# A change to a kernel

A Trainium2 kernel in raw Bass. Each change is traced through the code before it is run; then its result is given, and at the end why.

## The inputs

From the reference program:

~~~python
kernel_name = 'mk_adj_preln_d2_adj_r2_9ce8bd'
~~~

The reference program's inputs, by name, type and shape:

~~~text
x: float32 [2048, 512]
adj: float32 [2048, 2048]
L1_gnn_adj_scaling_factor: float32 []
L1_gnn_weight: float32 [512, 512]
L1_gnn_wgt_alpha: float32 []
L1_gnn_act_alpha: float32 []
L1_gnn_act_alpha2: float32 []
~~~

## The kernel

This version passes the check below. Parts that the changes do not touch are left out, as marked.

~~~python
from contextlib import ExitStack
import concourse.bass as bass
from concourse import mybir
ALU = mybir.AluOpType
ACT = mybir.ActivationFunctionType
AX_X = mybir.AxisListType.X
F32 = mybir.dt.float32
F32R = mybir.dt.float32r
BF16 = mybir.dt.bfloat16
P = 128
GROUP = 4
RING = 2
STAGE = 4
LN_EPS = 1e-5
ACT_LEVELS = 15.0
WGT_LEVELS = 7.0
ROUND = 12582912.0
FREE = 1
X_AFTER = 1
TINY = 2.0 ** -100
def chain_plans(starts):
    plans = {"act": {}, "dve": {}, "pe": {}}
    for j, s in enumerate(starts):
        for eng, parts in (("dve", ((s, 0), (s + 2, 1), (s + 4, 2), (s + 7, 3))),
                           ("act", ((s + 1, 0), (s + 3, 1), (s + 5, 2), (s + 6, 3))),
                           ("pe", ((s + 3, 2), (s + 4, 3)))):
            for k, part in parts:
                plans[eng].setdefault(k, []).append((j, part))
    return plans
def wait_for(eng, sem, value):
    if isinstance(value, int) and value <= 0:
        return
    eng.wait_ge(sem, value)
# ... lines 34 to 40 left out
):
    N, D = x.shape
    NB = N // P
    NG = NB // GROUP
    DC = D // P
    GC = GROUP * P
    STEPS = NG * NB
    assert N % (P * GROUP) == 0 and D == 512 and NB == NG * GROUP and DC == GROUP
    u_dram = nc.dram_tensor("u_scratch", [N, D], F32).ap()
    x1_dram = nc.dram_tensor("x1_scratch", [N, D], F32).ap()
    adj_rows = adj.rearrange("(k p) n -> p k n", p=P)
    x_rows = x.rearrange("(k p) d -> p k d", p=P)
# ... lines 53 to 55 left out
    w_rows = weight.rearrange("(c p) n -> p c n", p=P)
    plans = chain_plans([1, 3, 5, 8])
    last_plans = chain_plans([1, 3, 5, 7])
    LINKS_LAYERNORM = 6
    LINKS_CHAINS = 7 * GROUP
    with ExitStack() as ctx:
        def sb(name, shape, dt, where=ctx):
            return where.enter_context(nc.sbuf_tensor(name, shape, dt))
        def pb(name, shape, dt):
            return ctx.enter_context(nc.psum_tensor(name, shape, dt))
        def sem(name):
            return ctx.enter_context(nc.semaphore(name))
        adjT = sb("adjT", [P, NB, N], F32)
        with ExitStack() as left:
            vec = sb("vec", [P, NB, D], F32, left)
# ... lines 71 to 80 left out
        dinv = sb("dinv", [P, NB], F32)
        stats = sb("stats", [P, GROUP, 6], F32)
        mv = sb("mv", [P, GROUP, 2], F32)
        var_ = sb("var_", [P, NB], F32)
        root = sb("root", [P, NB], F32)
        rs = sb("rs", [P, NB], F32)
        newton = sb("newton", [P, NB], F32)
        nbias = sb("nbias", [P, GROUP], F32)
        wst = sb("wst", [P, 2 * DC + 2], F32)
        rowpart = sb("rowpart", [P, NG, NB], F32)
        colpart = sb("colpart", [P, NG * NB], F32)
        rowsum = sb("rowsum", [P, NB], F32)
        colsum = sb("colsum", [P, NB], F32)
        deg = sb("deg", [P, NB], F32)
        with ExitStack() as early:
            a_stage = sb("a_stage", [P, STAGE, GROUP, GC], F32, early)
            ident32 = sb("ident32", [P, P], F32, early)
        halves = sb("halves", [P, 4 * RING, D], F32R)
        hi, lo, vhi, vlo = (halves[:, i * RING:(i + 1) * RING, :] for i in range(4))
        hi_wide, lo_wide = (halves[:, i * 2 * RING:(i + 1) * 2 * RING, :] for i in range(2))
        rows = sb("rows", [P, GROUP, D], F32)
        h2q = sb("h2q", [P, D], BF16)
        h2qT = sb("h2qT", [P, DC, P], BF16)
        with ExitStack() as first:
            b_stage = sb("b_stage", [P, STAGE, GC], F32, first)
            w_sb = sb("w_sb", [P, DC, D], F32, first)
        sq = sb("sq", [P, NB, D], BF16)
        acc = pb("acc", [P, GROUP, D], F32)
        bank = [pb(f"bank{i}", [P, GC], F32) for i in range(GROUP)]
        sup = bank[0]
        t16 = bank[1][:, :].bitcast(BF16)
        vhi32 = vhi.bitcast(F32)
        def step(phase, q, k):
            return phase * STEPS + q * NB + k
        def slots(phase, q, k):
            n = step(phase, q, k)
            if phase < 2:
                return hi[:, k % RING, :], lo[:, k % RING, :], n - RING + 1
            free = n - 2 * RING + 1
            if isinstance(q, int):
                free = max(free, min(n - RING + 1, 2 * STEPS))
            return hi_wide[:, k % (2 * RING), :], lo_wide[:, k % (2 * RING), :], free
        params_loaded = sem("params_loaded")
        w_loaded = sem("w_loaded")
        x_loaded = sem("x_loaded")
        a_loaded = [sem(f"a_loaded{i}") for i in range(STAGE)]
        ident_made = sem("ident_made")
        ident_zeroed = sem("ident_zeroed")
        ones_made = sem("ones_made")
        a_rowsummed = sem("a_rowsummed")
        bank_filled = [sem(f"bank_filled{i}") for i in range(GROUP)]
        bank_drained = [sem(f"bank_drained{i}") for i in range(GROUP)]
# ... lines 133 to 135 left out
        var_made = sem("var_made")
        root_made = sem("root_made")
        norm_made = sem("norm_made")
        h_made = sem("h_made")
        dinv_made = sem("dinv_made")
        g_made = sem("g_made")
        wq_made = sem("wq_made")
        link_sem = sem("link_sem")
        b_loaded = [sem(f"b_loaded{i}") for i in range(STAGE)]
        b_formed = sem("b_formed")
        hi_made = sem("hi_made")
        lo_made = sem("lo_made")
        vhi_made = sem("vhi_made")
        vlo_made = sem("vlo_made")
        steps_done = sem("steps_done")
# ... lines 151 to 165 left out
        sq_widened_act = sem("sq_widened_act")
        sq_widened_dve = sem("sq_widened_dve")
        sq_made = sem("sq_made")
        root_degree, root_weights, root_block = NG + 1, NG + 2, NG + 3
        block = ctx.enter_context(nc.Block())
        @block.sync
        def _(sp):
            sp.sem_inc(u_stored, FREE * 16)
            def load_adj(rg):
                for cg in range(NG):
                    piece = rg * NG + cg
                    wait_for(sp, bank_filled[GROUP - 1], piece - STAGE + 1)
                    wait_for(sp, a_rowsummed, piece - STAGE + 1)
                    sp.dma_start(a_stage[:, cg, :, :],
                                 adj_rows[:, bass.ds(rg * GROUP, GROUP), cg * GC:(cg + 1) * GC]
                                 ).then_inc(a_loaded[cg], 16)
                    if cg == X_AFTER:
                        if not isinstance(rg, int):
                            sp.wait_ge(x_loaded, 16 * rg)
                        sp.dma_start(vec[:, bass.ds(rg * GROUP, GROUP), :],
                                     x_rows[:, bass.ds(rg * GROUP, GROUP), :]).then_inc(x_loaded, 16)
            load_adj(0)
            with sp.Fori(1, NG) as rg:
                load_adj(rg)
            sp.wait_ge(bank_filled[GROUP - 1], NG * NG)
            sp.wait_ge(a_rowsummed, NG * NG)
            def load_b(q):
                for k in range(NB):
                    wait_for(sp, hi_made, step(0, q, k) - STAGE + 1)
                    wait_for(sp, lo_made, step(0, q, k) - STAGE + 1)
                    sp.dma_start(b_stage[:, k % STAGE, :],
                                 adj_rows[:, k, bass.ds(q * GC, GC)]).then_inc(b_loaded[k % STAGE], 16)
                    if k == 7 and not (isinstance(q, int) and q == 0):
                        store_u(q - 1)
            def store_u(q):
                sp.wait_ge(u_made, GROUP * (q + 1))
                sp.dma_start(u_rows[:, bass.ds(q * GROUP, GROUP), :], rows[:, :, :]).then_inc(u_stored, 16)
            load_b(0)
            sp.dma_start(w_sb[:, :, :], w_rows).then_inc(w_loaded, 16)
            with sp.Fori(1, NG) as q:
                load_b(q)
            for g in range(NG - 1):
                sp.wait_ge(vlo_made, step(0, NG - 1, GROUP * (g + 1)))
                sp.wait_ge(vhi_made, step(0, NG - 1, GROUP * (g + 1)))
                if g == 0:
                    sp.wait_ge(u_stored, 16 * (FREE + NG - 1))
# ... lines 212 to 251 left out
        def _(pool):
            nc.gpsimd.memset(ident32[:, :], 0.0).then_inc(ident_zeroed, 1)
            nc.gpsimd.memset(ident16[:, :], 0.0).then_inc(ident_zeroed, 1)
            nc.gpsimd.memset(ones[:, :], 1.0).then_inc(ones_made, 1)
            pool.wait_ge(ident_zeroed, 2)
            for m in (ident32, ident16):
                nc.gpsimd.affine_select(out=m[:, :], in_=m[:, :], compare_op=ALU.not_equal, fill=1.0,
                                        base=0, pattern=[[-1, P]], channel_multiplier=1
                                        ).then_inc(ident_made, 1)
            def split_low(phase, q):
                for k in range(NB):
                    n = step(phase, q, k)
                    pool.wait_ge(vhi_made, n + 1)
                    wait_for(pool, steps_done, n - RING + 1)
                    nc.gpsimd.tensor_tensor(vlo[:, k % RING, :], vec[:, k, :], vhi32[:, k % RING, :],
                                            ALU.subtract).then_inc(vlo_made, 1)
            for phase in range(2):
                split_low(phase, 0)
                with pool.Fori(1, NG) as q:
                    split_low(phase, q)
            pool.wait_ge(lo_made, 2 * STEPS)
            for k in range(NB):
                hi_slot, lo_slot, free = slots(2, 0, k)
                pool.wait_ge(hi_made, step(2, 0, k) + 1)
                pool.wait_ge(steps_done, free)
                nc.gpsimd.tensor_tensor(lo_slot, adjT[:, k, 0:GC], hi_slot.bitcast(F32), ALU.subtract
                                        ).then_inc(lo_made, 1)
        @block.scalar
        def _(act):
            act.sem_inc(h2qT_made, FREE)
            act.sem_inc(sup_made, FREE)
            act.dma_start(par[:, :], params[:, :]).then_inc(params_loaded, 16)
            def take_root(count, width):
                act.wait_ge(var_made, count)
                nc.scalar.activation(root[:, 0:width], var_[:, 0:width], ACT.Sqrt).then_inc(root_made, 1)
            def phase0(rg):
                for cg in range(NG):
                    for kk in range(GROUP):
                        kb = cg * GROUP + kk
                        act.wait_ge(bank_filled[kk], rg * NG + cg + 1)
                        nc.scalar.activation(adjT[:, kb, bass.ds(rg * GC, GC)], bank[kk][:, :], ACT.Copy,
                                             accum_out=colpart[:, bass.ds(rg * NB + kb, 1)]
                                             ).then_inc(bank_drained[kk], 1)
                    if cg == X_AFTER:
                        take_root(rg + 1, GROUP)
                    elif cg == X_AFTER + 1:
                        act.wait_ge(norm_made, rg + 1)
                        for j in range(GROUP):
                            tile = vec[:, bass.ds(rg * GROUP + j, 1), :]
                            nc.scalar.activation(tile, tile, ACT.Relu, bias=nbias[:, j:j + 1],
                                                 scale=rs[:, j:j + 1]).then_inc(h_made, 1)
            phase0(0)
            with act.Fori(1, NG) as rg:
                phase0(rg)
            take_root(root_degree, NB)
            act.wait_ge(dinv_made, 1)
            def split_high(phase, q, k):
                n = step(phase, q, k)
                hi_slot, _, free = slots(phase, q, k)
                static = isinstance(q, int)
                if phase == 0 and static:
                    nc.scalar.activation(vec[:, k, :], vec[:, k, :], ACT.Copy, scale=dinv[:, k:k + 1]
                                         ).then_inc(g_made, 1)
                wait_for(act, steps_done, free)
                if phase < 2:
                    if phase == 0 and static:
                        act.wait_ge(g_made, k + 1)
                    if phase == 1 and static and k % GROUP == 0:
                        act.wait_ge(u_loaded[k // GROUP], 16)
                    nc.scalar.activation(vhi[:, k % RING, :], vec[:, k, :], ACT.Copy).then_inc(vhi_made, 1)
                if phase == 0:
                    act.wait_ge(b_formed, n + 1)
                    piece = b_stage[:, k % STAGE, :]
                else:
                    piece = adjT[:, k, bass.ds(q * GC, GC)]
                nc.scalar.activation(hi_slot, piece, ACT.Copy).then_inc(hi_made, 1)
            def weight_sums(k):
                if k < DC:
                    if k == 0:
                        act.wait_ge(w_loaded, 16)
                    wait_for(act, w_stat, k)
                    nc.scalar.activation(bank[3][:, :], w_sb[:, k, :], ACT.Copy,
                                         accum_out=wst[:, k:k + 1]).then_inc(w_stat, 1)
                elif 6 <= k < 6 + DC:
                    if k == 6:
                        act.wait_ge(w_mean, 1)
                    act.wait_ge(w_stat, DC + k - 6)
                    nc.scalar.activation(bank[3][:, :], w_sb[:, k - 6, :], ACT.Square,
                                         bias=wst[:, 2 * DC:2 * DC + 1],
                                         accum_out=wst[:, DC + k - 6:DC + k - 5]).then_inc(w_stat, 1)
                elif k == 11:
                    take_root(root_weights, 1)
# ... lines 344 to 348 left out
            def chain(g, j, part):
                i = g * GROUP + j
                if part == 0:
                    take_root(root_block + i, 1)
                elif part == 1:
                    act.wait_ge(norm_made, NG + 1 + i)
                    act.wait_ge(x1_stored[j], 16 * (g + 1))
                    nc.scalar.activation(rows[:, j, :], rows[:, j, :], ACT.Relu, bias=nbias[:, 0:1],
                                         scale=rs[:, 0:1]).then_inc(h2_made, 1)
                elif part == 2:
                    act.wait_ge(h2qT_ready, i + FREE + 1)
                    act.wait_ge(sup_ready, i + FREE)
                    nc.scalar.activation(h2qT[:, :, :], t16[:, 0:D].rearrange("p (c r) -> p c r", c=DC),
                                         ACT.Copy).then_inc(h2qT_made, 1)
                else:
                    act.wait_ge(sup_ready, i + FREE + 1)
                    nc.scalar.activation(rows[:, j, :], sup[:, :], ACT.Relu, scale=delta[:, 2:3]
                                         ).then_inc(sup_made, 1)
            def group(phase, q, plan, g=None):
                for k in range(NB):
                    if phase == 2 and isinstance(q, int) and k < NB // 2:
                        widen(k)
                    split_high(phase, q, k)
                    if phase == 1 and isinstance(q, int):
                        weight_sums(k)
                    for j, part in plan.get(k, ()):
                        chain(g, j, part)
            group(0, 0, {})
            with act.Fori(1, NG) as q:
                group(0, q, {})
            group(1, 0, {})
# ... lines 380 to 385 left out
        def _(dve):
            links = [0, 0]
            rounds = [0]
            def link(ins):
                links[1] += 1
                ins.then_inc(link_sem, 1)
                dve.wait_ge(link_sem, rounds[0] + links[0] + links[1])
            def links_close(times, per=None):
                assert per is None or links[1] == per, links
                links[0] += links[1] * times
                links[1] = 0
                rounds[0] = 0
            def rsqrt(width, requests):
                v, y, a = var_[:, 0:width], rs[:, 0:width], newton[:, 0:width]
                dve.wait_ge(root_made, requests)
                link(nc.vector.reciprocal(y, root[:, 0:width]))
                if width == 1:
                    link(nc.vector.scalar_tensor_tensor(out=a, in0=y, scalar=v, in1=y,
                                                        op0=ALU.mult, op1=ALU.mult))
                else:
                    link(nc.vector.tensor_tensor(a, y, v, ALU.mult))
                    link(nc.vector.tensor_tensor(a, a, y, ALU.mult))
                link(nc.vector.tensor_scalar(a, a, -0.5, 1.5, ALU.mult, ALU.add))
                link(nc.vector.tensor_tensor(y, y, a, ALU.mult))
# ... lines 410 to 416 left out
            link(nc.vector.tensor_tensor(kappa[:, :], kappa[:, :], delta[:, 3:4], ALU.mult))
            link(nc.vector.tensor_scalar(levels[:, :], ipar[:, 2:4], ACT_LEVELS, None, ALU.mult))
            links_close(1)
            def layernorm(rg):
                dve.wait_ge(x_loaded, 16 * (rg + 1))
                if not isinstance(rg, int):
                    rounds[0] = (rg - 1) * LINKS_LAYERNORM
                    dve.wait_ge(h_made, GROUP * rg)
                for j in range(GROUP):
                    nc.vector.bn_stats(out=stats[:, j, :], in_=vec[:, bass.ds(rg * GROUP + j, 1), :]
                                       .rearrange("p a d -> p (a d)"))
                dve.drain()
                for j in range(GROUP):
                    ins = nc.vector.bn_aggr(out=mv[:, j, :], in_=stats[:, j, :])
                link(ins)
                nc.vector.tensor_scalar(var_[:, 0:GROUP], mv[:, :, 1], LN_EPS, None, ALU.add
                                        ).then_inc(var_made, 1)
                rsqrt(GROUP, rg + 1)
                nc.vector.scalar_tensor_tensor(out=nbias[:, :], in0=mv[:, :, 0], scalar=-1.0,
                                               in1=rs[:, 0:GROUP],
                                               op0=ALU.mult, op1=ALU.mult).then_inc(norm_made, 1)
            def phase0(rg):
                for cg in range(NG):
                    dve.wait_ge(a_loaded[cg], 16 * (rg + 1))
                    nc.vector.tensor_reduce(out=rowpart[:, cg, bass.ds(rg * GROUP, GROUP)],
                                            in_=a_stage[:, cg, :, :], op=ALU.add, axis=AX_X
                                            ).then_inc(a_rowsummed, 1)
                    if cg == X_AFTER:
                        layernorm(rg)
            phase0(0)
            links_close(1, LINKS_LAYERNORM)
            with dve.Fori(1, NG) as rg:
                phase0(rg)
            links_close(NG - 1, LINKS_LAYERNORM)
            for b in range(GROUP):
                dve.wait_ge(bank_drained[b], NG * NG)
            dve.wait_ge(a_rowsummed, NG * NG)
            link(nc.vector.tensor_reduce(out=rowsum[:, :], in_=rowpart[:, :, :].rearrange("p c b -> p b c"),
                                         op=ALU.add, axis=AX_X))
            link(nc.vector.tensor_reduce(out=colsum[:, :], in_=colpart[:, :].rearrange("p (c b) -> p b c", c=NG),
                                         op=ALU.add, axis=AX_X))
            link(nc.vector.tensor_tensor(deg[:, :], rowsum[:, :], colsum[:, :], ALU.add))
            link(nc.vector.tensor_scalar(deg[:, :], deg[:, :], 0.5, 1.0, ALU.mult, ALU.add))
            nc.vector.tensor_scalar(var_[:, :], deg[:, :], TINY, None, ALU.max).then_inc(var_made, 1)
            rsqrt(NB, root_degree)
            nc.vector.scalar_tensor_tensor(out=dinv[:, :], in0=deg[:, :], scalar=0.0, in1=rs[:, :],
                                           op0=ALU.is_gt, op1=ALU.mult).then_inc(dinv_made, 1)
            links_close(1)
            def weights(k):
                mean, total, wf = wst[:, 2 * DC:2 * DC + 1], wst[:, 2 * DC + 1:2 * DC + 2], w_sb[:, :, :]
                if k == 5:
                    dve.wait_ge(w_total, 1)
                    link(nc.vector.tensor_reduce(out=total, in_=bank[0][:, 0:DC], op=ALU.add, axis=AX_X))
                    nc.vector.tensor_scalar(mean, total, -1.0 / (D * D), None, ALU.mult
                                            ).then_inc(w_mean, 1)
                elif k == 11:
                    dve.wait_ge(w_total, 2)
                    link(nc.vector.tensor_reduce(out=total, in_=bank[0][:, DC:2 * DC], op=ALU.add, axis=AX_X))
                    nc.vector.tensor_scalar(var_[:, 0:1], total, 1.0 / (D * D - 1), None, ALU.mult
                                            ).then_inc(var_made, 1)
                elif k == 12:
                    rsqrt(1, root_weights)
                    link(nc.vector.tensor_scalar(wf, wf, mean, rs[:, 0:1], ALU.add, ALU.mult))
                elif k == 13:
                    link(nc.vector.tensor_scalar(wf, wf, ipar[:, 1:2], 1.0, ALU.mult, ALU.min))
                elif k == 14:
                    link(nc.vector.tensor_scalar(wf, wf, -1.0, WGT_LEVELS, ALU.max, ALU.mult))
                elif k == 15:
                    nc.vector.tensor_scalar(wq[:, :, :], wf, ROUND, -ROUND, ALU.add, ALU.add
                                            ).then_inc(wq_made, 1)
            def form_b(q, k):
                dve.wait_ge(b_loaded[k % STAGE], 16 * (q * (NB // STAGE) + k // STAGE + 1))
                nc.vector.tensor_tensor(b_stage[:, k % STAGE, :], b_stage[:, k % STAGE, :],
                                        adjT[:, k, bass.ds(q * GC, GC)], ALU.add).then_inc(b_formed, 1)
            def split_low(phase, q, k):
                hi_slot, lo_slot, free = slots(phase, q, k)
                piece = b_stage[:, k % STAGE, :] if phase == 0 else adjT[:, k, bass.ds(q * GC, GC)]
                dve.wait_ge(hi_made, step(phase, q, k) + 1)
                wait_for(dve, steps_done, free)
                nc.vector.tensor_tensor(lo_slot, piece, hi_slot.bitcast(F32), ALU.subtract
                                        ).then_inc(lo_made, 1)
# ... lines 498 to 502 left out
            def drain(phase, q):
                for b in range(GROUP):
                    wait_bank(phase, q, b)
                    if phase == 0:
                        if b == 0:
                            dve.wait_ge(u_stored, 16 * (q + FREE))
                        nc.vector.scalar_tensor_tensor(
                            out=rows[:, b:b + 1, :], in0=acc[:, b:b + 1, :], scalar=0.5,
                            in1=vec[:, bass.ds(q * GROUP + b, 1), :],
                            op0=ALU.mult, op1=ALU.add).then_inc(acc_drained, 1)
                    elif phase == 1:
                        dve.wait_ge(xr_loaded[b], 16 * (q + 1))
                        nc.vector.tensor_tensor(rows[:, b, :], rows[:, b, :], acc[:, b, :], ALU.add
                                                ).then_inc(acc_drained, 1)
                    else:
                        dve.wait_ge(x1_loaded[b], 16 * (q + 1))
                        nc.vector.scalar_tensor_tensor(
                            out=rows[:, b, :], in0=acc[:, b, :], scalar=kappa[:, 0:1], in1=rows[:, b, :],
                            op0=ALU.mult, op1=ALU.add).then_inc(acc_drained, 1)
# ... lines 522 to 551 left out
            def group(phase, q, drained, plan, g=None):
                rounds[0] = 0 if isinstance(q, int) or not plan else (q - 1) * LINKS_CHAINS
                for k in range(0, NB, 2):
                    if phase == 0:
                        form_b(q, k)
                        form_b(q, k + 1)
                    own_low = phase < 2 or not isinstance(q, int)
                    if phase == 2 and not own_low:
                        widen(k)
                    if own_low:
                        split_low(phase, q, k)
                    if k == 0 and drained:
                        drain(*drained)
                    for j, part in plan.get(k, ()):
                        chain(g, j, part)
                    if phase == 1 and isinstance(q, int):
                        weights(k)
                    if own_low:
                        split_low(phase, q, k + 1)
                    if phase == 1 and isinstance(q, int):
                        weights(k + 1)
                    if k == 0 and drained and drained[0] == 0:
                        scale_u(drained[1])
                    for j, part in plan.get(k + 1, ()):
                        chain(g, j, part)
            def widen(k):
                if k == 4:
                    dve.wait_ge(vlo_made, 2 * STEPS)
                    dve.wait_ge(vhi_made, 2 * STEPS)
                for b in {4: range(8, 12), 10: (12,), 12: (13,), 14: (14,)}.get(k, ()):
                    widen_block(b)
            def widen_block(b):
                dve.wait_ge(sq_made, b + 1)
                nc.vector.tensor_copy(sq_wide[:, b, :], sq[:, b, :]).then_inc(sq_widened_dve, 1)
            group(0, 0, None, {})
            with dve.Fori(1, NG) as q:
                group(0, q, (0, q - 1), {})
            group(1, 0, (0, NG - 1), {})
# ... lines 590 to 601 left out
        def _(pe):
            pe.sem_inc(h2qT_ready, FREE)
            pe.sem_inc(sup_ready, FREE)
            pe.wait_ge(ones_made, 1)
            pe.wait_ge(ident_made, 2)
            def phase0(rg):
                for cg in range(NG):
                    piece = rg * NG + cg
                    pe.wait_ge(a_loaded[cg], 16 * (rg + 1))
                    for kk in range(GROUP):
                        wait_for(pe, bank_drained[kk], piece)
                        for r in range(GROUP):
                            ins = nc.tensor.transpose(bank[kk][:, r * P:(r + 1) * P],
                                                      a_stage[:, cg, r, kk * P:(kk + 1) * P], ident32[:, :])
                        ins.then_inc(bank_filled[kk], 1)
            phase0(0)
            with pe.Fori(1, NG) as rg:
                phase0(rg)
            def mm_step(phase, q, k):
                n = step(phase, q, k)
                hi_slot, lo_slot, _ = slots(phase, q, k)
                pe.wait_ge(hi_made, n + 1)
                if phase < 2:
                    pe.wait_ge(vhi_made, n + 1)
                    pe.wait_ge(vlo_made, n + 1)
                    moving = vhi[:, k % RING, :]
                else:
                    if isinstance(q, int):
                        if k < NB // 2:
                            pe.wait_ge(sq_widened_act, k + 1)
                        else:
                            pe.wait_ge(sq_widened_dve, k - NB // 2 + 1)
                    moving = sq_wide[:, k, :]
                pe.wait_ge(lo_made, n + 1)
                first, last = k == 0, k == NB - 1
                for b in range(GROUP):
                    hi_b, lo_b = hi_slot[:, b * P:(b + 1) * P], lo_slot[:, b * P:(b + 1) * P]
                    if first:
                        wait_for(pe, acc_drained, GROUP * (phase * NG + q - 1) + b + 1)
                    nc.tensor.matmul(acc[:, b, :], hi_b, moving, start=first, stop=False)
                    if phase < 2:
                        nc.tensor.matmul(acc[:, b, :], hi_b, vlo[:, k % RING, :], start=False, stop=False)
                    ins = nc.tensor.matmul(acc[:, b, :], lo_b, moving, start=False, stop=last)
                    if b == GROUP - 1:
                        ins.then_inc(steps_done, 1)
                    elif last:
                        ins.then_inc(acc_ready, 1)
            def chain(i, part):
                if part == 2:
                    pe.wait_ge(h2q_made, i + 1)
                    pe.wait_ge(h2qT_made, i + FREE)
                    for c in range(DC):
                        ins = nc.tensor.transpose(t16[:, c * P:(c + 1) * P], h2q[:, c * P:(c + 1) * P],
                                                  ident16[:, :])
                    ins.then_inc(h2qT_ready, 1)
                elif part == 3:
                    pe.wait_ge(h2qT_made, i + FREE + 1)
                    pe.wait_ge(sup_made, i + FREE)
                    for c in range(DC):
                        ins = nc.tensor.matmul(sup[:, :], h2qT[:, c, :], wq[:, c, :],
                                               start=c == 0, stop=c == DC - 1)
                    ins.then_inc(sup_ready, 1)
            def group(phase, q, plan, g=None):
                for k in range(NB):
                    mm_step(phase, q, k)
                    if phase == 1 and isinstance(q, int) and k in (3, 9):
                        total_weights(1 + k // 6)
                    for j, part in plan.get(k, ()):
                        chain(g * GROUP + j, part)
            def total_weights(count):
                cols = slice((count - 1) * DC, count * DC)
                pe.wait_ge(w_stat, count * DC)
                nc.tensor.matmul(bank[0][:, cols], ones[:, :], wst[:, cols], start=True, stop=True
                                 ).then_inc(w_total, 1)
            group(0, 0, {})
            with pe.Fori(1, NG) as q:
                group(0, q, {})
            group(1, 0, {})
            pe.wait_ge(wq_made, 1)
            with pe.Fori(1, NG) as q:
                group(1, q, plans["pe"], q - 1)
# ... lines 683 to 685 left out
_OUTS = [((2048, 512), "float32")]
def kernel(**inputs):
# ... lines 688 to 691 left out
    def scalar(name):
        return _np.asarray(inputs[name]).reshape(1, 1)
# ... lines 694 to 699 left out
    for name, a in given.items():
        a = _np.ascontiguousarray(a)
        arrays[f"in_{name}_dram"] = a
        args.append(nc.dram_tensor(f"in_{name}_dram", a.shape, _mybir.dt.from_np(a.dtype), kind="ExternalInput").ap())
    for i, (shape, dtype) in enumerate(_OUTS):
        dt = _mybir.dt.from_np(_np.dtype(dtype))
        args.append(nc.dram_tensor(f"out_{i}_dram", shape, dt, kind="ExternalOutput").ap())
# ... lines 707 to 710 left out
~~~

## The check

Each version is built for the chip and then run in the instruction-level simulator with its race detector on. The run must end, and the outputs must be finite and agree with the reference within bounds. A version can fail by a data race, a semaphore race, a deadlock, NaN or inf, wrong values, a read of memory that it has not written, or a refusal by the build. The simulator fills memory that was never written with NaN and refuses most reads of bytes that still belong to an earlier tile. The race detector takes semaphore waits and drains, with what follows from them, as order. Queue order serves between TensorE's matmuls and transposes, except in the row-tile case below; on another engine it does not order a compute instruction's write after an earlier compute instruction's read, whatever the distance. It also counts as data races, when nothing orders them, two engines on one PSUM bank and 32-partition quadrant, reads included; two matmuls from different row tiles of one tiling mode into one bank and quadrant; and two Pool instructions in which different Q7 cores both read or both write the same 16 partitions, the cores being counted from each operand's start partition. A wait on an engine's compute instruction covers its earlier compute instructions. Most reads of SBUF or PSUM bytes last written under another tensor's name are refused, padding included.

## Change 1, to the kernel above

~~~diff
--- before.py
+++ after.py
@@ -10,13 +10,13 @@
 P = 128
 GROUP = 4
 RING = 2
+A_STAGE = 3
 STAGE = 4
 LN_EPS = 1e-5
 ACT_LEVELS = 15.0
 WGT_LEVELS = 7.0
 ROUND = 12582912.0
 FREE = 1
-X_AFTER = 1
 TINY = 2.0 ** -100
 def chain_plans(starts):
     plans = {"act": {}, "dve": {}, "pe": {}}
@@ -56,7 +56,25 @@
     w_rows = weight.rearrange("(c p) n -> p c n", p=P)
     plans = chain_plans([1, 3, 5, 8])
     last_plans = chain_plans([1, 3, 5, 7])
-    LINKS_LAYERNORM = 6
+    SHELLS = [1, 2, 3, 0]
+    PIECES = []
+    HELD = []
+    for at, t in enumerate(SHELLS):
+        PIECES.append((t, t))
+        for c in SHELLS[at + 1:]:
+            PIECES += [(c, t), (t, c)]
+        HELD.append(len(PIECES) - 1)
+    FIRST_K = [t * GROUP + r for t in SHELLS for r in range(GROUP)]
+    X_BEFORE = {2: 0, 7: 1, 12: 2, 14: 3}
+    OPENING = (
+        [("piece", n) for n in range(4)] + [("norm", 0)] + [("piece", n) for n in range(4, 7)]
+        + [("degree", 0), ("piece", 7), ("step", 0), ("piece", 8), ("step", 1), ("norm", 1),
+           ("piece", 9), ("step", 2), ("piece", 10), ("step", 3), ("piece", 11), ("degree", 1),
+           ("piece", 12), ("step", 4), ("norm", 2), ("piece", 13), ("step", 5), ("step", 6),
+           ("norm", 3), ("piece", 14), ("step", 7), ("degree", 2), ("step", 8), ("piece", 15),
+           ("degree", 3)] + [("step", n) for n in range(9, NB)])
+    ROOTS = [what for what in OPENING if what[0] in ("norm", "degree")]
+    assert len(PIECES) == NG * NG and NG == 4
     LINKS_CHAINS = 7 * GROUP
     with ExitStack() as ctx:
         def sb(name, shape, dt, where=ctx):
@@ -92,12 +110,12 @@
         rowsum = sb("rowsum", [P, NB], F32)
         colsum = sb("colsum", [P, NB], F32)
         deg = sb("deg", [P, NB], F32)
-        with ExitStack() as early:
-            a_stage = sb("a_stage", [P, STAGE, GROUP, GC], F32, early)
-            ident32 = sb("ident32", [P, P], F32, early)
         halves = sb("halves", [P, 4 * RING, D], F32R)
         hi, lo, vhi, vlo = (halves[:, i * RING:(i + 1) * RING, :] for i in range(4))
         hi_wide, lo_wide = (halves[:, i * 2 * RING:(i + 1) * 2 * RING, :] for i in range(2))
+        with ExitStack() as early:
+            a_stage = sb("a_stage", [P, A_STAGE, GROUP, GC], F32, early)
+            ident32 = sb("ident32", [P, P], F32, early)
         rows = sb("rows", [P, GROUP, D], F32)
         h2q = sb("h2q", [P, D], BF16)
         h2qT = sb("h2qT", [P, DC, P], BF16)
@@ -112,6 +130,11 @@
         vhi32 = vhi.bitcast(F32)
         def step(phase, q, k):
             return phase * STEPS + q * NB + k
+        def held(n):
+            r = n % GROUP
+            if n < 2 * GROUP:
+                return adjT[:, r, 0:GC]
+            return a_stage[:, HELD[n // GROUP] % A_STAGE, r, :]
         def slots(phase, q, k):
             n = step(phase, q, k)
             if phase < 2:
@@ -122,8 +145,8 @@
             return hi_wide[:, k % (2 * RING), :], lo_wide[:, k % (2 * RING), :], free
         params_loaded = sem("params_loaded")
         w_loaded = sem("w_loaded")
-        x_loaded = sem("x_loaded")
-        a_loaded = [sem(f"a_loaded{i}") for i in range(STAGE)]
+        x_loaded = [sem(f"x_loaded{i}") for i in range(NG)]
+        a_loaded = [sem(f"a_loaded{i}") for i in range(A_STAGE)]
         ident_made = sem("ident_made")
         ident_zeroed = sem("ident_zeroed")
         ones_made = sem("ones_made")
@@ -166,44 +189,41 @@
         sq_widened_act = sem("sq_widened_act")
         sq_widened_dve = sem("sq_widened_dve")
         sq_made = sem("sq_made")
-        root_degree, root_weights, root_block = NG + 1, NG + 2, NG + 3
+        root_weights = len(ROOTS) + 1
+        root_block = root_weights + 1
         block = ctx.enter_context(nc.Block())
         @block.sync
         def _(sp):
             sp.sem_inc(u_stored, FREE * 16)
-            def load_adj(rg):
-                for cg in range(NG):
-                    piece = rg * NG + cg
-                    wait_for(sp, bank_filled[GROUP - 1], piece - STAGE + 1)
-                    wait_for(sp, a_rowsummed, piece - STAGE + 1)
-                    sp.dma_start(a_stage[:, cg, :, :],
-                                 adj_rows[:, bass.ds(rg * GROUP, GROUP), cg * GC:(cg + 1) * GC]
-                                 ).then_inc(a_loaded[cg], 16)
-                    if cg == X_AFTER:
-                        if not isinstance(rg, int):
-                            sp.wait_ge(x_loaded, 16 * rg)
-                        sp.dma_start(vec[:, bass.ds(rg * GROUP, GROUP), :],
-                                     x_rows[:, bass.ds(rg * GROUP, GROUP), :]).then_inc(x_loaded, 16)
-            load_adj(0)
-            with sp.Fori(1, NG) as rg:
-                load_adj(rg)
-            sp.wait_ge(bank_filled[GROUP - 1], NG * NG)
-            sp.wait_ge(a_rowsummed, NG * NG)
+            for n, (rg, cg) in enumerate(PIECES):
+                if n in X_BEFORE:
+                    group_rows = slice(SHELLS[X_BEFORE[n]] * GROUP, (SHELLS[X_BEFORE[n]] + 1) * GROUP)
+                    sp.dma_start(vec[:, group_rows, :], x_rows[:, group_rows, :]
+                                 ).then_inc(x_loaded[X_BEFORE[n]], 16)
+                before = n - A_STAGE
+                wait_for(sp, bank_filled[GROUP - 1], before + 1)
+                wait_for(sp, a_rowsummed, before + 1)
+                if before in HELD:
+                    sp.wait_ge(b_formed, GROUP * (HELD.index(before) + 1))
+                sp.dma_start(a_stage[:, n % A_STAGE, :, :],
+                             adj_rows[:, rg * GROUP:(rg + 1) * GROUP, cg * GC:(cg + 1) * GC]
+                             ).then_inc(a_loaded[n % A_STAGE], 16)
+            sp.wait_ge(bank_filled[GROUP - 1], len(PIECES) - 1)
+            sp.wait_ge(a_rowsummed, len(PIECES) - 1)
             def load_b(q):
                 for k in range(NB):
-                    wait_for(sp, hi_made, step(0, q, k) - STAGE + 1)
-                    wait_for(sp, lo_made, step(0, q, k) - STAGE + 1)
+                    sp.wait_ge(hi_made, step(0, q, k) - STAGE + 1)
+                    sp.wait_ge(lo_made, step(0, q, k) - STAGE + 1)
                     sp.dma_start(b_stage[:, k % STAGE, :],
                                  adj_rows[:, k, bass.ds(q * GC, GC)]).then_inc(b_loaded[k % STAGE], 16)
-                    if k == 7 and not (isinstance(q, int) and q == 0):
+                    if k == 7:
                         store_u(q - 1)
             def store_u(q):
                 sp.wait_ge(u_made, GROUP * (q + 1))
                 sp.dma_start(u_rows[:, bass.ds(q * GROUP, GROUP), :], rows[:, :, :]).then_inc(u_stored, 16)
-            load_b(0)
-            sp.dma_start(w_sb[:, :, :], w_rows).then_inc(w_loaded, 16)
             with sp.Fori(1, NG) as q:
                 load_b(q)
+            sp.dma_start(w_sb[:, :, :], w_rows).then_inc(w_loaded, 16)
             for g in range(NG - 1):
                 sp.wait_ge(vlo_made, step(0, NG - 1, GROUP * (g + 1)))
                 sp.wait_ge(vhi_made, step(0, NG - 1, GROUP * (g + 1)))
@@ -258,14 +278,34 @@
                 nc.gpsimd.affine_select(out=m[:, :], in_=m[:, :], compare_op=ALU.not_equal, fill=1.0,
                                         base=0, pattern=[[-1, P]], channel_multiplier=1
                                         ).then_inc(ident_made, 1)
+            def split_step(n, s, k):
+                pool.wait_ge(vhi_made, n + 1)
+                wait_for(pool, steps_done, n - RING + 1)
+                nc.gpsimd.tensor_tensor(vlo[:, s % RING, :], vec[:, k, :], vhi32[:, s % RING, :],
+                                        ALU.subtract).then_inc(vlo_made, 1)
             def split_low(phase, q):
                 for k in range(NB):
-                    n = step(phase, q, k)
-                    pool.wait_ge(vhi_made, n + 1)
-                    wait_for(pool, steps_done, n - RING + 1)
-                    nc.gpsimd.tensor_tensor(vlo[:, k % RING, :], vec[:, k, :], vhi32[:, k % RING, :],
-                                            ALU.subtract).then_inc(vlo_made, 1)
-            for phase in range(2):
+                    split_step(step(phase, q, k), k, k)
+            def form_held(shell):
+                piece, t = HELD[shell], SHELLS[shell]
+                pool.wait_ge(a_rowsummed, piece + 1)
+                pool.wait_ge(bank_filled[GROUP - 1], piece + 1)
+                for kk in range(GROUP):
+                    pool.wait_ge(bank_drained[kk], piece if shell < NG - 1 else piece + 1)
+                if shell == 1:
+                    pool.wait_ge(hi_made, GROUP)
+                    pool.wait_ge(lo_made, GROUP)
+                for r in range(GROUP):
+                    nc.gpsimd.tensor_tensor(held(shell * GROUP + r), a_stage[:, piece % A_STAGE, r, :],
+                                            adjT[:, t * GROUP + r, 0:GC], ALU.add).then_inc(b_formed, 1)
+            for what, n in OPENING:
+                if what == "degree":
+                    form_held(n)
+                elif what == "step":
+                    split_step(n, n, FIRST_K[n])
+            with pool.Fori(1, NG) as q:
+                split_low(0, q)
+            for phase in range(1, 2):
                 split_low(phase, 0)
                 with pool.Fori(1, NG) as q:
                     split_low(phase, q)
@@ -284,39 +324,45 @@
             def take_root(count, width):
                 act.wait_ge(var_made, count)
                 nc.scalar.activation(root[:, 0:width], var_[:, 0:width], ACT.Sqrt).then_inc(root_made, 1)
-            def phase0(rg):
-                for cg in range(NG):
-                    for kk in range(GROUP):
-                        kb = cg * GROUP + kk
-                        act.wait_ge(bank_filled[kk], rg * NG + cg + 1)
-                        nc.scalar.activation(adjT[:, kb, bass.ds(rg * GC, GC)], bank[kk][:, :], ACT.Copy,
-                                             accum_out=colpart[:, bass.ds(rg * NB + kb, 1)]
-                                             ).then_inc(bank_drained[kk], 1)
-                    if cg == X_AFTER:
-                        take_root(rg + 1, GROUP)
-                    elif cg == X_AFTER + 1:
-                        act.wait_ge(norm_made, rg + 1)
-                        for j in range(GROUP):
-                            tile = vec[:, bass.ds(rg * GROUP + j, 1), :]
-                            nc.scalar.activation(tile, tile, ACT.Relu, bias=nbias[:, j:j + 1],
-                                                 scale=rs[:, j:j + 1]).then_inc(h_made, 1)
-            phase0(0)
-            with act.Fori(1, NG) as rg:
-                phase0(rg)
-            take_root(root_degree, NB)
-            act.wait_ge(dinv_made, 1)
+            def drain_piece(n):
+                rg, cg = PIECES[n]
+                if n == len(PIECES) - 1:
+                    act.wait_ge(lo_made, 2 * GROUP)
+                for kk in range(GROUP):
+                    kb = cg * GROUP + kk
+                    act.wait_ge(bank_filled[kk], n + 1)
+                    nc.scalar.activation(adjT[:, kb, rg * GC:(rg + 1) * GC], bank[kk][:, :], ACT.Copy,
+                                         accum_out=colpart[:, rg * NB + kb:rg * NB + kb + 1]
+                                         ).then_inc(bank_drained[kk], 1)
+            def normalise(shell):
+                take_root(ROOTS.index(("norm", shell)) + 1, GROUP)
+                act.wait_ge(norm_made, shell + 1)
+                for j in range(GROUP):
+                    tile = vec[:, SHELLS[shell] * GROUP + j, :]
+                    nc.scalar.activation(tile, tile, ACT.Relu, bias=nbias[:, j:j + 1],
+                                         scale=rs[:, j:j + 1]).then_inc(h_made, 1)
+            def split_first(n):
+                wait_for(act, steps_done, n - RING + 1)
+                act.wait_ge(g_made, n + 1)
+                nc.scalar.activation(vhi[:, n % RING, :], vec[:, FIRST_K[n], :], ACT.Copy
+                                     ).then_inc(vhi_made, 1)
+                act.wait_ge(b_formed, n + 1)
+                nc.scalar.activation(hi[:, n % RING, :], held(n), ACT.Copy).then_inc(hi_made, 1)
+            for what, n in OPENING:
+                if what == "piece":
+                    drain_piece(n)
+                elif what == "norm":
+                    normalise(n)
+                elif what == "degree":
+                    take_root(ROOTS.index(("degree", n)) + 1, GROUP)
+                else:
+                    split_first(n)
             def split_high(phase, q, k):
                 n = step(phase, q, k)
                 hi_slot, _, free = slots(phase, q, k)
-                static = isinstance(q, int)
-                if phase == 0 and static:
-                    nc.scalar.activation(vec[:, k, :], vec[:, k, :], ACT.Copy, scale=dinv[:, k:k + 1]
-                                         ).then_inc(g_made, 1)
                 wait_for(act, steps_done, free)
                 if phase < 2:
-                    if phase == 0 and static:
-                        act.wait_ge(g_made, k + 1)
-                    if phase == 1 and static and k % GROUP == 0:
+                    if phase == 1 and isinstance(q, int) and k % GROUP == 0:
                         act.wait_ge(u_loaded[k // GROUP], 16)
                     nc.scalar.activation(vhi[:, k % RING, :], vec[:, k, :], ACT.Copy).then_inc(vhi_made, 1)
                 if phase == 0:
@@ -373,7 +419,6 @@
                         weight_sums(k)
                     for j, part in plan.get(k, ()):
                         chain(g, j, part)
-            group(0, 0, {})
             with act.Fori(1, NG) as q:
                 group(0, q, {})
             group(1, 0, {})
@@ -417,50 +462,54 @@
             link(nc.vector.tensor_tensor(kappa[:, :], kappa[:, :], delta[:, 3:4], ALU.mult))
             link(nc.vector.tensor_scalar(levels[:, :], ipar[:, 2:4], ACT_LEVELS, None, ALU.mult))
             links_close(1)
-            def layernorm(rg):
-                dve.wait_ge(x_loaded, 16 * (rg + 1))
-                if not isinstance(rg, int):
-                    rounds[0] = (rg - 1) * LINKS_LAYERNORM
-                    dve.wait_ge(h_made, GROUP * rg)
+            def sum_piece(n):
+                rg, cg = PIECES[n]
+                dve.wait_ge(a_loaded[n % A_STAGE], 16 * (n // A_STAGE + 1))
+                nc.vector.tensor_reduce(out=rowpart[:, cg, rg * GROUP:(rg + 1) * GROUP],
+                                        in_=a_stage[:, n % A_STAGE, :, :], op=ALU.add, axis=AX_X
+                                        ).then_inc(a_rowsummed, 1)
+            def layernorm(shell):
+                dve.wait_ge(x_loaded[shell], 16)
                 for j in range(GROUP):
-                    nc.vector.bn_stats(out=stats[:, j, :], in_=vec[:, bass.ds(rg * GROUP + j, 1), :]
-                                       .rearrange("p a d -> p (a d)"))
-                dve.drain()
+                    ins = nc.vector.bn_stats(out=stats[:, j, :], in_=vec[:, SHELLS[shell] * GROUP + j, :])
+                link(ins)
                 for j in range(GROUP):
                     ins = nc.vector.bn_aggr(out=mv[:, j, :], in_=stats[:, j, :])
                 link(ins)
                 nc.vector.tensor_scalar(var_[:, 0:GROUP], mv[:, :, 1], LN_EPS, None, ALU.add
                                         ).then_inc(var_made, 1)
-                rsqrt(GROUP, rg + 1)
+                rsqrt(GROUP, ROOTS.index(("norm", shell)) + 1)
                 nc.vector.scalar_tensor_tensor(out=nbias[:, :], in0=mv[:, :, 0], scalar=-1.0,
                                                in1=rs[:, 0:GROUP],
                                                op0=ALU.mult, op1=ALU.mult).then_inc(norm_made, 1)
-            def phase0(rg):
-                for cg in range(NG):
-                    dve.wait_ge(a_loaded[cg], 16 * (rg + 1))
-                    nc.vector.tensor_reduce(out=rowpart[:, cg, bass.ds(rg * GROUP, GROUP)],
-                                            in_=a_stage[:, cg, :, :], op=ALU.add, axis=AX_X
-                                            ).then_inc(a_rowsummed, 1)
-                    if cg == X_AFTER:
-                        layernorm(rg)
-            phase0(0)
-            links_close(1, LINKS_LAYERNORM)
-            with dve.Fori(1, NG) as rg:
-                phase0(rg)
-            links_close(NG - 1, LINKS_LAYERNORM)
-            for b in range(GROUP):
-                dve.wait_ge(bank_drained[b], NG * NG)
-            dve.wait_ge(a_rowsummed, NG * NG)
-            link(nc.vector.tensor_reduce(out=rowsum[:, :], in_=rowpart[:, :, :].rearrange("p c b -> p b c"),
-                                         op=ALU.add, axis=AX_X))
-            link(nc.vector.tensor_reduce(out=colsum[:, :], in_=colpart[:, :].rearrange("p (c b) -> p b c", c=NG),
-                                         op=ALU.add, axis=AX_X))
-            link(nc.vector.tensor_tensor(deg[:, :], rowsum[:, :], colsum[:, :], ALU.add))
-            link(nc.vector.tensor_scalar(deg[:, :], deg[:, :], 0.5, 1.0, ALU.mult, ALU.add))
-            nc.vector.tensor_scalar(var_[:, :], deg[:, :], TINY, None, ALU.max).then_inc(var_made, 1)
-            rsqrt(NB, root_degree)
-            nc.vector.scalar_tensor_tensor(out=dinv[:, :], in0=deg[:, :], scalar=0.0, in1=rs[:, :],
-                                           op0=ALU.is_gt, op1=ALU.mult).then_inc(dinv_made, 1)
+            def degrees(shell):
+                blocks = slice(SHELLS[shell] * GROUP, (SHELLS[shell] + 1) * GROUP)
+                deg_t = deg[:, blocks]
+                dve.wait_ge(a_rowsummed, HELD[shell] + 1)
+                for b in range(GROUP):
+                    dve.wait_ge(bank_drained[b], HELD[shell] + 1)
+                link(nc.vector.tensor_reduce(out=rowsum[:, blocks], in_=rowpart[:, :, blocks]
+                                             .rearrange("p c b -> p b c"), op=ALU.add, axis=AX_X))
+                link(nc.vector.tensor_reduce(out=colsum[:, blocks],
+                                             in_=colpart[:, :].rearrange("p (c b) -> p b c", c=NG)[:, blocks, :],
+                                             op=ALU.add, axis=AX_X))
+                link(nc.vector.tensor_tensor(deg_t, rowsum[:, blocks], colsum[:, blocks], ALU.add))
+                link(nc.vector.tensor_scalar(deg_t, deg_t, 0.5, 1.0, ALU.mult, ALU.add))
+                nc.vector.tensor_scalar(var_[:, 0:GROUP], deg_t, TINY, None, ALU.max).then_inc(var_made, 1)
+                dve.wait_ge(h_made, GROUP * sum(w == "norm" for w, _ in OPENING[:OPENING.index(("degree", shell))]))
+                rsqrt(GROUP, ROOTS.index(("degree", shell)) + 1)
+                link(nc.vector.scalar_tensor_tensor(out=dinv[:, blocks], in0=deg_t, scalar=0.0,
+                                                    in1=rs[:, 0:GROUP], op0=ALU.is_gt, op1=ALU.mult))
+                for k in range(blocks.start, blocks.stop):
+                    nc.vector.tensor_scalar(vec[:, k, :], vec[:, k, :], dinv[:, k:k + 1], None, ALU.mult
+                                            ).then_inc(g_made, 1)
+            def split_first(n):
+                dve.wait_ge(hi_made, n + 1)
+                wait_for(dve, steps_done, n - RING + 1)
+                nc.vector.tensor_tensor(lo[:, n % RING, :], held(n), hi[:, n % RING, :].bitcast(F32),
+                                        ALU.subtract).then_inc(lo_made, 1)
+            for what, n in OPENING:
+                {"piece": sum_piece, "norm": layernorm, "degree": degrees, "step": split_first}[what](n)
             links_close(1)
             def weights(k):
                 mean, total, wf = wst[:, 2 * DC:2 * DC + 1], wst[:, 2 * DC + 1:2 * DC + 2], w_sb[:, :, :]
@@ -485,7 +534,7 @@
                     nc.vector.tensor_scalar(wq[:, :, :], wf, ROUND, -ROUND, ALU.add, ALU.add
                                             ).then_inc(wq_made, 1)
             def form_b(q, k):
-                dve.wait_ge(b_loaded[k % STAGE], 16 * (q * (NB // STAGE) + k // STAGE + 1))
+                dve.wait_ge(b_loaded[k % STAGE], 16 * ((q - 1) * (NB // STAGE) + k // STAGE + 1))
                 nc.vector.tensor_tensor(b_stage[:, k % STAGE, :], b_stage[:, k % STAGE, :],
                                         adjT[:, k, bass.ds(q * GC, GC)], ALU.add).then_inc(b_formed, 1)
             def split_low(phase, q, k):
@@ -583,7 +632,6 @@
             def widen_block(b):
                 dve.wait_ge(sq_made, b + 1)
                 nc.vector.tensor_copy(sq_wide[:, b, :], sq[:, b, :]).then_inc(sq_widened_dve, 1)
-            group(0, 0, None, {})
             with dve.Fori(1, NG) as q:
                 group(0, q, (0, q - 1), {})
             group(1, 0, (0, NG - 1), {})
@@ -604,19 +652,15 @@
             pe.sem_inc(sup_ready, FREE)
             pe.wait_ge(ones_made, 1)
             pe.wait_ge(ident_made, 2)
-            def phase0(rg):
-                for cg in range(NG):
-                    piece = rg * NG + cg
-                    pe.wait_ge(a_loaded[cg], 16 * (rg + 1))
-                    for kk in range(GROUP):
-                        wait_for(pe, bank_drained[kk], piece)
-                        for r in range(GROUP):
-                            ins = nc.tensor.transpose(bank[kk][:, r * P:(r + 1) * P],
-                                                      a_stage[:, cg, r, kk * P:(kk + 1) * P], ident32[:, :])
-                        ins.then_inc(bank_filled[kk], 1)
-            phase0(0)
-            with pe.Fori(1, NG) as rg:
-                phase0(rg)
+            def transpose_piece(n):
+                pe.wait_ge(a_loaded[n % A_STAGE], 16 * (n // A_STAGE + 1))
+                for kk in range(GROUP):
+                    wait_for(pe, bank_drained[kk], n)
+                    for r in range(GROUP):
+                        ins = nc.tensor.transpose(bank[kk][:, r * P:(r + 1) * P],
+                                                  a_stage[:, n % A_STAGE, r, kk * P:(kk + 1) * P],
+                                                  ident32[:, :])
+                    ins.then_inc(bank_filled[kk], 1)
             def mm_step(phase, q, k):
                 n = step(phase, q, k)
                 hi_slot, lo_slot, _ = slots(phase, q, k)
@@ -673,7 +717,11 @@
                 pe.wait_ge(w_stat, count * DC)
                 nc.tensor.matmul(bank[0][:, cols], ones[:, :], wst[:, cols], start=True, stop=True
                                  ).then_inc(w_total, 1)
-            group(0, 0, {})
+            for what, n in OPENING:
+                if what == "piece":
+                    transpose_piece(n)
+                elif what == "step":
+                    mm_step(0, 0, n)
             with pe.Fori(1, NG) as q:
                 group(0, q, {})
             group(1, 0, {})
~~~

### Trace

1. The diff in order.
 - Constants: `A_STAGE = 3` is added and `X_AFTER` removed. New tables are `SHELLS`, `PIECES`, `HELD`, `FIRST_K`, `X_BEFORE`, `OPENING`, `ROOTS`.
 - SBUF: `a_stage` shrinks from 4 to 3 slots and moves behind `halves`. `held(n)` is new.
 - Semaphores: `x_loaded` becomes four, `a_loaded` three; the root counts are renumbered.
 - SP: piece loads follow `PIECES`; `load_b(0)` goes; the `w_sb` load comes after the loop.
 - Pool: `split_step` and `form_held` are added.
 - ACT: `drain_piece`, `normalise`, `split_first`.
 - DVE: `sum_piece`, `layernorm`, `degrees`, `split_first`; `form_b` counts from q-1.
 - PE: `transpose_piece`, with steps interleaved.

2. Tables by hand. t=1: n0 (1,1), n1 (2,1), n2 (1,2), n3 (3,1), n4 (1,3), n5 (0,1), n6 (1,0). t=2: n7 (2,2), n8 (3,2), n9 (2,3), n10 (0,2), n11 (2,0). t=3: n12 (3,3), n13 (0,3), n14 (3,0). t=0: n15 (0,0). So HELD = [6, 11, 14, 15], with slots 0, 2, 2, 0. Each shell's last piece is (t,0), that is adj rows t, columns 0..511. `FIRST_K` is 4..15 then 0..3.

3. Does `held` compute column group 0 of adj + adj^T? `form_held` adds `a_stage[..r..]` (row block 4t+r, columns 0..511) to `adjT[:, 4t+r, 0:GC]`. That part of adjT comes from piece rg=0, cg=t: n5, n10, n13, n15. For shells 0 to 2 the wait `bank_drained >= piece` covers pieces up to 5, 10, 13; the last shell waits for 16, piece 15. The values are right, and the drains are complete.

4. Where do the sums land? For n<8 `held` is `adjT[:, r, 0:GC]`, written under blocks 0..3, columns 0..511; these bytes belong to piece 15 (rg 0, cg 0), drained last. ACT's piece 15 waits `lo_made >= 8`, so the lo subtractions of steps 0..7 are done, and each follows its own hi. Shell 1 overwrites the same bytes after `hi_made >= 4` and `lo_made >= 4`. For shells 2 and 3 `held` is the a_stage slot, in place: slot 14%3=2, slot 15%3=0. Pool reads and writes it elementwise, same partitions, after `a_rowsummed` and `bank_filled` reach piece+1, so both other readers are finished.

5. a_stage reuse. Load n waits `bank_filled[3] >= n-2` and `a_rowsummed >= n-2`. If n-3 is in HELD: n=9 (piece 6) waits `b_formed >= 4`; n=14 (piece 11) waits 8; pieces 14 and 15 have no successor. Is `bank_filled[3]` enough for the other kk? PE order covers earlier transposes. Is there a cycle? Load 9 needs form_held(0): rowsummed 7, filled 7, drained 6. It does not need piece 9. Load 14 needs form_held(1): rowsummed 12, drained 11, and `hi_made`/`lo_made` 4, i.e. steps 0..3, which precede in OPENING on every engine. No cycle there.

6. Deadlock walk over OPENING: P0-3, N0, P4-6, D0, P7, S0, P8, S1, N1, P9, S2, P10, S3, P11, D1, P12, S4, N2, P13, S5, S6, N3, P14, S7, D2, S8, P15, D3, S9... DVE at D0 waits `bank_drained >= 7`; ACT drains P6 before. ACT takes the root at D0 after `var_made`; DVE then scales. ACT drains P7 and S0 needs `g_made` 1 and `b_formed` 1. P9's load needs b_formed 4, formed from D0. S3 hi/lo precede D1 on ACT and DVE. lo for S2 needs `steps_done >= 1`; PE's mm 0 comes after P7. PE mm 3 needs hi, lo, vhi, vlo 4; Pool's order is D0, S0..S3, D1, S4.., S7, D2, S8, D3. P13's load needs piece 10 only. P14's load needs b_formed 8, from D1. P15's load needs piece 12. P15's drain waits lo 8, S7, earlier on DVE. D2 on Pool waits rowsummed 15, filled 15, drained 14. D2 on DVE waits drained 15, and ACT has drained P14 before S7. S8 needs g_made 9: D2 scaling. Shell 3 rowsummed 16 likewise. Nothing circular.

7. Root counts. ROOTS order: N0, D0, N1, D1, N2, N3, D2, D3, requests 1..8. DVE makes `var_made` in the same order, and ACT takes in the same order. `root_weights` = 9, `root_block` = 10. The kept chain line `act.wait_ge(norm_made, NG + 1 + i)` matches: `norm_made` gets 4 from layernorm. The DVE chain side is left out, yet it names `root_block` in the earlier version as well, so the renaming holds if the name is used.

8. Are `rs` and `nbias` rewritten while ACT still reads them? At D0 `h_made >= 4` is waited before rsqrt. N1 follows D0, whose rsqrt overwrote `rs`; N1's own rsqrt and `nbias` overwrite come after that wait of 4. D1: names N0, N1 before it, 8. N2 follows D1. N3 follows N2 directly, with no degree between: `layernorm(3)` has no `h_made` wait. Its `rsqrt` waits `root_made >= 6`. ACT issues N2's four Relus, then P13, S5, S6, then N3's Sqrt; does the Sqrt's completion cover the Relus? The check says a wait on an engine's compute instruction covers its earlier compute instructions. So `reciprocal(y)` after root_made 6 follows N2's Relus reading `rs` and `nbias`. Ordered. Writing `var_` at N3: ACT's read of N2 is done, since rsqrt waited root_made 5. `root` at D0: Sqrt rewrites it after `var_made` 2, incremented by an instruction behind N0's reciprocal. Fine.

9. `stats` and `mv`: N1's bn_stats rewrites what N0's bn_aggr read; link waits covered that. `mv` read by N0's nbias op is rewritten by N1's aggr after D0's links, which cover earlier DVE ones. For N2 to N3: the N2 nbias instruction carries `norm_made`, which ACT waits for; DVE then runs P13, S5, S6. N3's `link` on the fourth bn_stats completes later, covering that nbias read before bn_aggr writes mv. Closed by `link(ins)`. `var_` written after is read by ops that linked.

10. vec scaling: `degrees` writes `vec[:, k]` after `h_made` counts: D0 has N0 → 4; D1 → 8; D2 → 16. SHELLS[shell] rows normalised. D2's vec is shell 2. `dinv` linked before its scalar read. ACT vhi waits g_made n+1. Pool's vlo reads vec after vhi_made. Good.

11. PSUM banks: transposes wait `bank_drained[kk] >= n`; mm steps use acc. `acc` first step: `wait_for(pe, acc_drained, ... -3+b..)` for q=0 is non-positive. TensorE orders itself.

12. colpart and rowpart: `degrees(0)` reads rowpart[:, all c, blocks 4..7], needing pieces (1,c): n0, 2, 4, 6, present. colpart index rg*NB+kb for kb in 4..7: (rg,1): n0, 1, 3, 5. Present. The sliced rearrange reads only those. `rowpart[:, cg, ...]` written by DVE itself then read: `a_rowsummed` wait. `drain_piece` column sums for kb use accumulation over rg; right.

13. SBUF aliasing: `a_stage` and `ident32` (24 KiB + 512 B against the former 32.5 KiB) are released at `early` and `rows`, `h2q`, `h2qT`, `b_stage`, `w_sb` reuse the space. `halves` now precedes, so hi during the opening does not overlap a_stage. Sizes: rows 8192, h2q 1024, h2qT 1024, b_stage 8192, w_sb 8192, total 26624 against 24576+512 = 25088. So a_stage slot 0 is bytes 0..8191 (rows), slot 1 8192..16383 (h2q, h2qT, b_stage slots 0..2), slot 2 16384..24575 (b_stage slot 3 from 16384, w_sb from 18432). Placed after: sq.

14. Who still reads held slots 0 and 2 when those names are written? b_stage slots 0, 1, 2 (slot 1 of a_stage): last piece there is 13; SP waits filled 15 and rowsummed 15. load_b(1) k=0: `hi_made >= 16-3 = 13`, so held(8..11) in slot 2 is read by then, also `lo_made >= 13`. b_stage slot 3, k=3, waits 16. rows sits on slot 0, held(12..15): written by drain at q=1 k=0 after `split_low(0,1,0)` and bank waits, with the first write needing acc from steps through 15, which needs lo 15. `w_sb` loads after the loop. ident32 at 24576..25087 lies inside w_sb, loaded long after PE. SP's wait of 15 rather than 16: piece 15 is in slot 0, rows, covered by drain needing step 15.

15. Does the end of a_stage's last word matter: is w_sb's load ordered with load_b? SP's last waits in load_b(3) k=15: hi 60. Fine. w_sb load later than before, while `w_loaded` is waited at phase 1; SP reaches it after store_u(2), whose u_made comes from DVE in the loop. Then SP proceeds to `u_stored`. No cycle seen.

16. b_formed now rises from Pool for 16, then DVE's `form_b`: the race question. DVE's form_b(1,0) waits b_loaded[0] >= 16, whose load followed hi_made 13, hence b_formed 13 only. Could DVE's increment 17 arrive before Pool's 14..16? DVE had itself run split_first(15), waiting hi_made 16, and ACT waited b_formed 16. So all Pool increments precede. ACT's waits n+1 for n<16 are met only by Pool.

17. hi/lo ring in split_first: ACT hi waits steps_done n-1; the `lo` too. vhi overwritten: waits steps_done n-1, but Pool's vlo read of vhi[n-2] precedes step n-2. Good. hi overwrite against DVE lo read: lo_made waited by PE. Loop entry q=1 uses n=16 consistently.

18. `x_loaded` loads: vec written by DMA into `vec` rows, fresh. `form_held`'s operands: SBUF fp32 only, `held` non-matmul; hi is F32R, read by bitcast. ACT reading held under F32 is legal. Pool in-place tensor_tensor cores share native partitions, and consecutive ones touch other blocks. Shell 1 rewriting held(0..3) bytes: Pool's own earlier writes were consumed by hi 4, which followed b_formed 4. P15's ACT write of adjT blocks 0..3 against Pool writes: after lo 8. Pool's later form_held(3) reads them after drained 16.

19. form_held(1) reads a_stage slot 2 for n11 and adjT block 8+r, writing adjT block r: distinct. adjT's `[0:GC]` blocks 0..3 are not otherwise read before P15. `form_held` waits drained on all four banks but shell 2's `held` write on slot 2 does not collide with load 15 (slot 0).

20. Weighing. No fault stands. The riskiest access is the borrowing of `adjT[:, r, 0:GC]`, closed by `act.wait_ge(lo_made, 2 * GROUP)`; next the N2 to N3 reuse of `rs`, closed by root order. The unprinted parts of chain and wait_bank rest unseen. The forecast is a pass.

Verdict before the run: it passes the check (chance of passing: 80 in 100).

### Result

The version passed the check.

## Why change 1 passed

A near version failed with a data race:

~~~text
RaceCondition: Single-core race (core 0)
READ(rowpart) without proper synchronization with prior op WRITE(rowpart) which is DVE instruction #28, but this READ is only synchronized with DVE instructions through #27.
Prior Instruction I-1863 : DVE TensorReduce wait:S[a_loaded1]>=32 out=[dt.float32@rowpart_set+52:[[64, 128], [1, 4]]] in=[dt.float32@a_stage_set+2048:[[6144, 128], [512, 4], [1, 512]]] op=AluOpType.add axis=AxisListType.X  update:S[a_rowsummed]++1
[cut]
~~~

From that version to this one:

~~~diff
--- before.py
+++ after.py
@@ -486,4 +486,5 @@
                 blocks = slice(SHELLS[shell] * GROUP, (SHELLS[shell] + 1) * GROUP)
                 deg_t = deg[:, blocks]
+                dve.wait_ge(a_rowsummed, HELD[shell] + 1)
                 for b in range(GROUP):
                     dve.wait_ge(bank_drained[b], HELD[shell] + 1)
~~~

The place most easily broken is the first read in `degrees`. `link(nc.vector.tensor_reduce(out=rowsum[:, blocks], in_=rowpart[:, :, blocks]` reads sums that the same engine has just written in `sum_piece`. For shell 0 these are pieces 0, 2, 4 and 6.

What holds it is `dve.wait_ge(a_rowsummed, HELD[shell] + 1)`, a wait for 7, since each sum increments `a_rowsummed`. The near version lacks exactly that line.

Its message names a write at `rowpart_set+52`, which is 3*16+4: cg 3, rg 1, piece 4. That write waited `S[a_loaded1]>=32`, and 4 % 3 = 1 and 4 // 3 + 1 = 2 agree. The reader is not printed; it is likely the `rowsum` reduction of shell 0.

The `bank_drained` wait for 7 does not replace the line. It leads back through ACT and PE to the load of piece 6, which waited only for `a_rowsummed` 4, so pieces 0 to 3. The opening's layernorm is covered through `norm_made`; the sum of piece 4 is the next DVE instruction after it, which fits "#28" and "through #27".

The rule is the check's: queue position on DVE is not order. The Trainium skill's page on VectorE likewise says that the drain after each op does not make a same-engine read-after-write safe.

On a chip. No chip run of this version is shown, and a pass in the simulator leaves that open.

The trace in hindsight. The forecast was right. Step 12 decided it: it lists pieces 0, 2, 4 and 6 for `rowpart` and closes the read with the `a_rowsummed` wait, though without testing whether `bank_drained` alone would have served. The near version's message shows that it would not. No step that the forecast rests on is false. Step 13's "Placed after: sq" is wrong if it means behind `w_sb`: `first` has closed before `sq` is allocated, so its 16384 bytes reuse those of `b_stage` and `w_sb`. Step 20 ranks the borrowed `adjT[:, r, 0:GC]` as riskiest; no run shows a version without its guard.

Steps 7, 14 and 15 leaned on left-out lines: the DVE side of `chain` for `root_block`, `wait_bank` for the first write of `rows`, and `scale_u`, which likely makes `u_made`. The pass settles these for the simulator only, as it does the opening's freedom from deadlock in steps 5 and 6 and the reuse of `rs` in step 8.

To carry over. When a loop of partial sums is reordered so that one engine reads its own recent results early, look for a wait on the semaphore of those very writes. Count how far any wait through other engines really reaches back.
